# A change to a kernel

A Trainium2 kernel in raw Bass. Each change is traced through the code before it is run; then its result is given, and at the end why.

## The inputs

From the reference program:

~~~python
kernel_name = 'mk_cond_seq_d2_seqx_r2_52c14e'
~~~

The reference program's inputs, by name, type and shape:

~~~text
x: float32 [8, 512, 512]
cond_1024: float32 [8, 512]
L0_cond_g1: float32 [512]
L0_cond_w_ada1: float32 [1024, 512]
L0_cond_b_ada1: float32 [1024]
L0_cond_w_qkv: float32 [1536, 512]
L0_cond_b_qkv: float32 [1536]
L0_cond_w_proj: float32 [512, 512]
L0_cond_b_proj: float32 [512]
L0_cond_g2: float32 [512]
L0_cond_w_ada2: float32 [1024, 512]
L0_cond_b_ada2: float32 [1024]
L0_cond_w_fc1: float32 [2048, 512]
L0_cond_b_fc1: float32 [2048]
L0_cond_w_fc2: float32 [512, 2048]
L0_cond_b_fc2: float32 [512]
L1_cond_norm1_w: float32 [512]
L1_cond_film1_w: float32 [512, 1024]
L1_cond_film1_b: float32 [1024]
L1_cond_q_w: float32 [512, 512]
L1_cond_q_b: float32 [512]
L1_cond_k_w: float32 [512, 512]
L1_cond_k_b: float32 [512]
L1_cond_v_w: float32 [512, 512]
L1_cond_v_b: float32 [512]
L1_cond_proj_w: float32 [512, 512]
L1_cond_proj_b: float32 [512]
L1_cond_norm2_w: float32 [512]
L1_cond_film2_w: float32 [512, 1024]
L1_cond_film2_b: float32 [1024]
L1_cond_mlp_w1: float32 [512, 2048]
L1_cond_mlp_b1: float32 [2048]
L1_cond_mlp_w2: float32 [2048, 512]
L1_cond_mlp_b2: float32 [512]
~~~

## The kernel

This version passes the check below. Parts that the changes do not touch are left out, as marked.

~~~python
from contextlib import ExitStack
import concourse.bass as bass
from concourse import mybir
import numpy as np
ALU = mybir.AluOpType
ACT = mybir.ActivationFunctionType
AX = mybir.AxisListType
F32 = mybir.dt.float32
BF16 = mybir.dt.bfloat16
FP8 = mybir.dt.float8e4
P = 128
B, T, D, H = 8, 512, 512, 16
HD = D // H
FF = 4 * D
TT = T // P
KC = D // P
FC = FF // P
G = P // HD
# ... lines 19 to 23 left out
STACK = 3 * HD
MEMORY = 53120
N_BIAS = 36
MAX_ROWS = 2
# ... lines 28 to 31 left out
UNITS = 2
QK_W, VP_W, W1_W, W2_W = 0, 1, 2, 6
N_UNITS = 10
class Signal:
    def __init__(self, sem, per, start=0):
        self.sem, self.per, self.start = sem, per, start
# ... lines 38 to 47 left out
def by_query_at(c, n):
# ... lines 49 to 54 stand in the diff
    jobs = []
    turn = [0]
    def general(name):
        jobs.append((name, turn[0] % 4))
        turn[0] += 1
    for t in range(TT):
        general(("xq", 0, t))
    general(("scale",))
# ... lines 63 to 74 stand in the diff
            else:
# ... lines 76 to 117 left out
def two_blocks(nc, a, out):
# ... lines 119 to 123 left out
    with ExitStack() as ctx:
# ... lines 125 to 128 left out
        def signal(name, per, start=0):
            return Signal(sem(name), per, start)
# ... lines 131 to 154 left out
        bias_row = fp32(5, D)
        BV0, BP0, BF2, BP1, BM2 = range(5)
# ... lines 157 to 173 left out
        v0 = fp32(TT, D)
# ... lines 175 to 197 left out
        plan0, used0 = plan_banks(block0_jobs())
# ... lines 199 to 212 left out
        film_in = signal("film_in", 1)
# ... lines 214 to 220 stand in the diff
        y_magic = signal("y_magic", 12)
# ... lines 222 to 227 stand in the diff
        parts_out = signal("parts_out", 32 * KC)
# ... lines 229 to 255 left out
        def done(eng, plan, job, i):
            b, n = plan[job]
            eng.wait_ge(free[b].sem, free[b](i, n + 1))
        def all_done(eng, plan, jobs, i, taking=None):
            last = {}
# ... lines 261 to 266 left out
        prep = {name: sem(f"prep_{name}") for name in (
            "const", "abs", "total", "ternary", "turned", "read", "chain", "cond", "cond_turned",
            "cond_copied", "emb", "emb_done", "rows_out", "film_turned", "film_copied", "bias_turned",
            "bias_copied", "split_high", "split_low", "ones_rows", "scales_ready", "join_full",
            "join_hi", "join_small", "joined")}
# ... lines 272 to 278 left out
        piece_out = [sem(f"piece_out{n}") for n in range(UNITS)]
# ... lines 280 to 288 left out
        TERNARY = [("ada1", stage0[:, 0:4096], ada_w[0], 2 * D, D, 4),
# ... lines 290 to 303 left out
        N_PIECES = N_UNITS - W1_W
        plain = [memory[:, first_act + n * 2048:first_act + (n + 1) * 2048].rearrange("p (k n) -> p k n", k=KC)
                 for n in range(4)]
        turned_q, turned_k, turned_v = x1, y1, plain[0]
        value_rows = wide.rearrange("p a n -> p (a n)")[:, 0:KC * P].rearrange("p (k n) -> p k n", k=KC)
        TURN_Q, TURN_K, JOIN_QK, TURN_V, JOIN_VP, SMALL, VALUE_BIAS = 0, 4, 8, 12, 16, 20, 21
        def prep_sync(sp):
            sp.dma_start(cond_c, a["cond_1024"]).then_inc(loaded["cond"], 16)
            def load_ternary(n):
                name, stage, _, rows, cols, _ = TERNARY[n]
# ... lines 314 to 331 left out
            for k, src in enumerate((a["L0_cond_b_qkv"][2 * D:3 * D], a["L0_cond_b_proj"], a["L0_cond_b_fc2"],
                                     a["L1_cond_proj_b"], a["L1_cond_mlp_b2"])):
                sp.dma_start(bias_row[:, k], src.partition_broadcast(P)).then_inc(loaded["rows"], 16)
# ... lines 335 to 337 left out
            sp.dma_start(stage2_v, film[0]).then_inc(loaded["film1"], 16)
# ... lines 339 to 351 left out
        def load_piece(act, n):
            act.dma_start(pieces[n % 2].rearrange("p (k n) -> p k n", k=KC),
                          srcs[n].rearrange("(k p) n -> p k n", p=P)).then_inc(piece_in[n % 2], 16)
        def store_piece(act, n):
            act.wait_ge(prep["split_low"], n + 1)
# ... lines 357 to 363 stand in the diff
                store_piece(act, n - 1)
                if n + 1 < N_PIECES:
                    load_piece(act, n + 1)
        def load_plain(act):
            names = ("L1_cond_q_w", "L1_cond_k_w", "L1_cond_v_w", "L1_cond_proj_w")
            for n, name in enumerate(names):
                act.dma_start(plain[n], a[name].rearrange("(k p) n -> p k n", p=P)).then_inc(join_in[n], 16)
        def join_take(pe, n):
# ... lines 372 to 377 stand in the diff
                pe.wait_ge(prep["join_full"], TURN_K)
            for k in range(KC):
                b = join_take(pe, first + k)
# ... lines 381 to 392 stand in the diff
                                   start=(k == 0), stop=(k == KC - 1))
                mm.then_inc(prep["join_full"], 1)
        def join_small(pe):
            pe.wait_ge(prep["join_small"], 1 + KC)
            b = join_take(pe, SMALL)
            for n, (left, first) in enumerate(((turned_k, 8), (turned_q, 12))):
                for m in range(KC):
                    for k in range(KC):
                        pe.matmul(banks[:, b, 4 * n + m:4 * n + m + 1], left[:, k, m * P:(m + 1) * P],
                                  bias_cols[:, first + k:first + k + 1], start=(k == 0), stop=(k == KC - 1))
            for k in range(KC):
# ... lines 404 to 409 stand in the diff
            mm.then_inc(prep["join_full"], 1)
        def read_weight_act(act, dst, first):
            for k in (0, 2):
# ... lines 413 to 428 stand in the diff
        def store_joined(act, u, first):
            for n in range(2):
                act.wait_ge(join_free[n], first // 2 + 2)
            act.dma_start(weights_d[u], ring[:, u]).then_inc(piece_out[u], 16)
        def join_rows(dve):
            dve.wait_ge(prep["bias_copied"], 1)
            dve.tensor_tensor(bq_times_bk, bias_cols[:, 8:12], bias_cols[:, 12:16], ALU.mult
                              ).then_inc(prep["join_small"], 1)
            for k in range(KC):
                dve.tensor_scalar(value_rows[:, k], ones, bias_cols[:, 16 + k:17 + k], None, ALU.mult
                                  ).then_inc(prep["join_small"], 1)
        def read_small(dve):
            dve.wait_ge(prep["join_full"], SMALL + 1)
# ... lines 442 to 447 left out
            dve.wait_ge(prep["join_full"], VALUE_BIAS + 1)
            dve.tensor_tensor(bias_row[:, BP1], banks[:, 7], bias_row[:, BP1], ALU.add
                              ).then_inc(prep["joined"], 1)
        def split_low(dve, n):
            dve.wait_ge(prep["split_high"], n + 1)
            dve.tensor_tensor(ring[:, n % UNITS, KC * D:2 * KC * D], pieces[n % 2],
                              ring[:, n % UNITS, 0:KC * D], ALU.subtract).then_inc(prep["split_low"], 1)
# ... lines 455 to 460 left out
        def prep_scalar(act):
            def magnitudes(w):
                name, stage, _, rows, cols, which = TERNARY[w]
# ... lines 464 to 466 left out
                act.activation(ring.rearrange("p u n -> p (u n)")[:, 0:rows * cols // P], stage, ACT.Abs,
                               accum_out=abs_w[:, which:which + 1]).then_inc(prep["abs"], 1)
            magnitudes(0)
# ... lines 470 to 476 stand in the diff
            pool.memset(half_neg, -0.5).then_inc(prep["const"], 1)
# ... lines 478 to 548 left out
        def prep_tensor(pe):
# ... lines 550 to 563 left out
            def condition(e):
# ... lines 565 to 571 left out
                for h in range(2):
                    for k in range(KC):
                        left = cond_qT[:, k] if e < 2 else cond_T[:, k]
                        right = (ada_w[e] if e < 2 else film_v)[:, k, h * D:(h + 1) * D]
# ... lines 576 to 622 left out
        def residual_bias0(pool, i, a, t):
            row = bias_row[:, BP0 if a == 0 else BF2]
            pool.wait_ge(y_mul.sem, y_mul(i, a * TT + t + 1))
            pool.tensor_tensor(x0[:, t], (x_next if a == 0 else x0)[:, t], row, ALU.add).then_inc(x0_bias.sem, 1)
        def gain0(dve, i, a, tiles=range(TT)):
            if a == 0:
                dve.wait_ge(x_in.sem, x_in(i, 16 * TT))
            dve.wait_ge(ada_in.sem, ada_in(i, 16 * (a + 1)))
            dve.wait_ge(rstd0_ok.sem, rstd0_ok(i, 2 * a + 2))
            for t in tiles:
                dve.scalar_tensor_tensor(out=y[:, t], in0=(x_next if a == 0 else x0)[:, t],
                                         scalar=rstd0[:, a, t:t + 1], in1=ada[:, 0], op0=ALU.mult,
                                         op1=ALU.mult).then_inc(y_mul.sem, 1)
        def shift0(dve, i, a, tiles=range(TT)):
            for t in tiles:
                dve.wait_ge(y_mul.sem, y_mul(i, a * TT + t + 1))
                dve.tensor_tensor(y[:, t], y[:, t], ada[:, 1], ALU.add).then_inc(y_full.sem, 1)
        def divide0(dve, i):
            done(dve, plan0, ("sumT", KC - 1), i)
            for t in range(TT):
                b = ready(dve, plan0, ("oT", t), i)
                r = sum_inv[:, t].unsqueeze(2).to_broadcast([P, H, HD])
# ... lines 645 to 657 stand in the diff
            dve.wait_ge(amax_ok.sem, amax_ok(i, (c + 1) * TT))
# ... lines 659 to 670 left out
        def whole0(dve, i, c, tiles=range(TT)):
            for t in tiles:
                dve.wait_ge(y_magic.sem, y_magic(i, c * TT + t + 1))
                if c > 0:
                    ready(dve, plan0, ("xq", c - 1, t), i)
                dve.tensor_scalar(y_int[:, t], y[:, t], MAGIC, None,
                                  ALU.subtract).then_inc(y_int_ok.sem, 1)
# ... lines 678 to 703 left out
        def qk_product(pe, i, c, parts="qk"):
            if c == 0:
                all_done(pe, plan0, [("xq", 0, t) for t in range(TT)], i, ("q", 0))
            for a, name in enumerate("qk"):
                if name not in parts:
                    continue
                b = take(pe, plan0, (name, c), i)
                settle(pe)
                for k in range(KC):
                    mm = pe.matmul(banks[:, b], w0_qkv[:, k, a * D + c * P:a * D + (c + 1) * P],
                                   xq[:, k], start=(k == 0), stop=(k == KC - 1))
                mm.then_inc(full[b].sem, 1)
        def qk_scale(dve, i, c, parts="qk"):
# ... lines 717 to 725 left out
        def qk_low(dve, i, c, parts="qk"):
# ... lines 727 to 736 left out
        def qk_high(act, i, c, parts="qk"):
            for a, name in enumerate("qk"):
                if name not in parts:
                    continue
                done(act, plan0, (name, c), i)
                if c > 0:
                    act.wait_ge(parts_out.sem, parts_out(i, 32 * c))
                act.activation(part_hi[:, a], qk_f[:, a], ACT.Identity,
                               bias=bias_cols[:, a * KC + c:a * KC + c + 1]).then_inc(hi_ok.sem, 1)
# ... lines 746 to 751 left out
        def stack_parts(sp, i, c):
# ... lines 753 to 756 left out
            for a, (stack, parts) in enumerate(((q_stack, (0, 1, 0)), (k_stack, (0, 0, 1)))):
                for r, part in enumerate(parts):
# ... lines 759 to 777 stand in the diff
                pe.wait_ge(stacked[c].sem, stacked[c](i, 96))
# ... lines 779 to 805 left out
        def scores_by_key(pe, i, c, n):
            kt, j = divmod(n, G)
# ... lines 808 to 810 left out
            rows = STACK + MAX_ROWS
# ... lines 812 to 828 left out
        def sum_keys(eng, i, c, n):
            e = c * G * TT + n
            kt, j = divmod(n, G)
            done(eng, plan0, ("st", c, n), i)
            if kt == 1:
# ... lines 834 to 837 left out
                eng.tensor_tensor(y[:, j], expo[:, (e - G) % RING], expo[:, e % RING],
                                   ALU.add).then_inc(keysum.sem, 1)
            elif kt > 1:
                eng.wait_ge(keysum.sem, keysum(i, keysum_at(c, n - G)))
                eng.tensor_tensor(y[:, j], y[:, j], expo[:, e % RING], ALU.add).then_inc(keysum.sem, 1)
# ... lines 843 to 848 stand in the diff
                h = (c * G + j) * HD
                mm = pe.matmul(banks[j * HD:(j + 1) * HD, 4], v0[:, kt, h:h + HD], expo[:, e % RING],
                               start=(kt == 0), stop=(kt == TT - 1), tile_position=(0, j * HD))
            mm.then_inc(full[4].sem if kt == TT - 1 else pv_done.sem, 1)
# ... lines 853 to 943 left out
        def whole_hidden(dve, i, t):
            dve.wait_ge(h_magic.sem, h_magic(i, t + 1))
# ... lines 946 to 961 stand in the diff
# ... lines 962 to 968 left out
        def block0_out(dve, i, t):
            b = ready(dve, plan0, ("fc2", t), i)
            dve.wait_ge(x0_bias.sem, x0_bias(i, TT + t + 1))
            dve.scalar_tensor_tensor(out=x0[:, t], in0=banks[:, b], scalar=h_deq[:, t:t + 1],
                                     in1=x0[:, t], op0=ALU.mult, op1=ALU.add).then_inc(free[b].sem, 1)
# ... lines 974 to 998 left out
        def squares1(act, i, a):
            rows, normed = ((x0, y), (x1, y1))[a]
# ... lines 1001 to 1011 left out
        def norm1(dve, i, a, tiles=range(TT)):
            dve.wait_ge(rstd1_ok.sem, rstd1_ok(i, 2 * a + 2))
            rows, normed = ((x0, y), (x1, y1))[a]
# ... lines 1015 to 1019 left out
        def residual_bias1(pool, i, a, t):
# ... lines 1021 to 1025 left out
            pool.tensor_tensor(x1[:, t], x1[:, t], row, ALU.add).then_inc(x1_bias.sem, 1)
# ... lines 1027 to 1035 left out
        def film_full(dve, i, a, c):
            n = a * KC + c
            if c == 0:
                dve.wait_ge(film_in.sem, film_in(i, 1))
            b = ready(dve, *turned_job(a, c), i)
            if n >= 2:
                dve.wait_ge(h1_lo.sem, h1_lo(i, n - 1))
            dve.tensor_scalar(wide[:, n % 2], banks[:, b], film_now[:, 2 * a, c:c + 1],
                              film_now[:, 2 * a + 1, c:c + 1], ALU.mult, ALU.add).then_inc(free[b].sem, 1)
        def film_low(dve, i, a, c):
# ... lines 1046 to 1057 stand in the diff
        def q1(pe, i, c):
            if c == 0:
                pe.wait_ge(h1_lo.sem, h1_lo(i, KC))
            u = unit(pe, i, QK_W)
# ... lines 1062 to 1194 left out
        def fc2_add1(dve, i, g, t):
# ... lines 1196 to 1202 left out
            dve.tensor_tensor(dst[:, t], banks[:, b], src[:, t], ALU.add).then_inc(free[b].sem, 1)
        def store_out(sp, i, t):
            done(sp, plan1, ("fc2", 3, t), i)
            sp.dma_start(out_d[i, :, t], y1[:, t]).then_inc(out_done.sem, 16)
        M = [("fc1", 0, m) for m in range(4)]
# ... lines 1208 to 1226 stand in the diff
            sp.wait_ge(prep["emb"], 4)
            sp.wait_ge(prep["rows_out"], 16)
            def load_x(rows, i):
                for t in range(TT):
                    sp.dma_start(x_next[:, t], rows[i, :, t]).then_inc(x_in.sem, 16)
# ... lines 1232 to 1239 left out
            def both(i, j, ahead):
                units(j, 2, 3)
                if i is not None:
# ... lines 1243 to 1245 left out
                    sp.wait_ge(y_full.sem, y_full(i, TT))
# ... lines 1247 to 1257 left out
                if ahead:
                    ready(sp, plan0, ("oT", TT - 1), i)
# ... lines 1260 to 1266 stand in the diff
                    units(j, N_UNITS, N_UNITS + 1)
# ... lines 1268 to 1275 left out
            for u in range(UNITS):
                sp.wait_ge(piece_out[u], 16 * N_UNITS // UNITS)
# ... lines 1278 to 1285 left out
        def _(pool):
            prep_low(pool)
            def lows1(j, jobs):
                if j is not None:
                    for name, *at in jobs:
                        if name == "fc1":
                            hidden_low(pool, j, *at)
            def both(i, j):
                if i is not None:
                    rstd_of0(pool, i, 0)
# ... lines 1296 to 1306 stand in the diff
                        residual_bias0(pool, i, 0, t)
# ... lines 1308 to 1323 left out
            pool.wait_ge(loaded["rows"], 80)
# ... lines 1325 to 1330 left out
        def _(act):
            prep_scalar(act)
            def highs1(j, jobs):
                if j is not None:
                    for name, *at in jobs:
                        if name in ("q", "v"):
                            qv_high(act, j, "qv".index(name), *at)
                        elif name == "s":
                            exp_1(act, j, *at)
                        elif name == "pT":
                            p_high(act, j, *at)
                        elif name == "fc1":
                            gelu_1(act, j, *at)
                        elif name == "square":
                            squares1(act, j, 1)
                        elif name == "film":
# ... lines 1347 to 1393 stand in the diff
                    if i is not None and c > 0:
                        exponential(act, i, c - 1, n)
                    highs1(j, ACT_AT.get((c, n), []))
# ... lines 1397 to 1401 left out
                    copy_o(act, i, KC - 1)
# ... lines 1403 to 1437 stand in the diff
                        hand_over(act, i, j, t)
# ... lines 1439 to 1448 left out
        def _(dve):
            prep_vector(dve)
            dve.wait_ge(loaded["rows"], 80)
            dve.wait_ge(out_done.sem, out_done.start)
            def lows1(j, jobs):
                if j is not None:
                    for name, *at in jobs:
# ... lines 1456 to 1472 left out
                        elif name == "full":
                            film_full(dve, j, 1, *at)
                        elif name == "low":
# ... lines 1476 to 1524 stand in the diff
                if i is not None:
                    qk_low(dve, i, 0)
                    qk_scale(dve, i, 1)
# ... lines 1528 to 1538 stand in the diff
                    if i is not None:
# ... lines 1540 to 1551 left out
                lows1(j, M[0:1])
                if i is not None:
                    invert_sums(dve, i, KC - 1)
# ... lines 1555 to 1611 stand in the diff
            both(None, B - 1)
        @block.tensor
        def _(pe):
# ... lines 1615 to 1617 left out
            def products1(j, jobs):
                if j is not None:
                    for name, *at in jobs:
                        if name == "q":
                            q1(pe, j, *at)
                        elif name == "v":
                            v1(pe, j, *at)
                        elif name == "r":
                            r_1(pe, j)
                        elif name == "s":
                            s1(pe, j, *at)
                        elif name == "pT":
                            turn_p1(pe, j, *at)
                        elif name == "proj":
                            proj1(pe, j, *at)
                        elif name == "fc1":
                            fc1_1(pe, j, *at)
                        elif name == "fc2":
# ... lines 1636 to 1678 stand in the diff
                        scores_by_key(pe, i, c - 1, n)
# ... lines 1680 to 1691 left out
                if i is not None:
# ... lines 1693 to 1715 stand in the diff
                products1(j, M[29:])
# ... lines 1717 to 1735 left out
~~~

## The check

Each version is built for the chip and then run in the instruction-level simulator with its race detector on. The run must end, and the outputs must be finite and agree with the reference within bounds. A version can fail by a data race, a semaphore race, a deadlock, NaN or inf, wrong values, a read of memory that it has not written, or a refusal by the build. The simulator fills memory that was never written with NaN and refuses most reads of bytes that still belong to an earlier tile.

## Change 1, to the kernel above

~~~diff
--- before.py
+++ after.py
@@ -49,6 +49,7 @@
     q = n if c == 0 else c * HEADS + LEAD + n
     return divmod(q, HEADS) if q < KC * HEADS else None
 LATE_QK = {(0, 5): ("q", 2), (0, 10): ("k", 2), (1, 3): ("q", 3), (1, 6): ("k", 3)}
+V_AT = {(0, 7): (0, 1), (0, 13): (2, 3)}
 SUM_AT, SUMT_AT = 3, 6
 MAX_AT = {(0, 17): 0, **{(c, 10): c for c in range(1, KC)}}
 def block0_jobs():
@@ -63,12 +64,13 @@
     for c in range(2):
         general(("q", c))
         general(("k", c))
-    for t in range(TT):
-        general(("v", t))
     turn[0] = 0
     for c, n in slots():
         if (c, n) in LATE_QK:
             jobs.append((LATE_QK[c, n], 5))
+        if (c, n) in V_AT:
+            for t in V_AT[c, n]:
+                general(("v", t))
         if by_query_at(c, n):
             if c == 0:
                 general(("s", *by_query_at(c, n)))
@@ -214,7 +216,7 @@
         sq0 = signal("sq0", 8)
         rstd0_ok = signal("rstd0_ok", 4)
         y_mul = signal("y_mul", 8)
-        y_full = signal("y_full", 12)
+        y_full = signal("y_full", 8)
         amax_ok = signal("amax_ok", 12)
         q_small = signal("q_small", 6)
         quant_ok = signal("quant_ok", 6)
@@ -222,6 +224,7 @@
         y_int_ok = signal("y_int_ok", 12)
         x0_bias = signal("x0_bias", 8)
         diag_ok = signal("diag_ok", 4)
+        v0_bias = signal("v0_bias", 4)
         hi_ok = signal("hi_ok", 8)
         lo_ok = signal("lo_ok", 8)
         stacked = [signal(f"stacked{c}", 96) for c in range(KC)]
@@ -357,7 +360,8 @@
             act.dma_start(weights_d[W1_W + n], ring[:, n % UNITS]).then_inc(piece_out[n % UNITS], 16)
         def split_high(act, n):
             act.wait_ge(piece_in[n % 2], 16 * (n // 2 + 1))
-            act.wait_ge(piece_out[n % UNITS], 16 * (n // UNITS + 1))
+            if n >= UNITS:
+                act.wait_ge(piece_out[n % UNITS], 16 * (n // UNITS))
             act.activation(ring[:, n % UNITS, 0:KC * D], pieces[n % 2], ACT.Copy
                            ).then_inc(prep["split_high"], 1)
             if n > 0:
@@ -372,6 +376,7 @@
             if n >= 2:
                 pe.wait_ge(join_free[n % 2], n // 2)
             return 6 + n % 2
+        PIECE_AT = {(0, 4): 0, (0, 16): 1, (1, 8): 2, (2, 4): 3, (2, 12): 4, (3, 8): 5, (4, 2): 6, (4, 10): 7}
         def turn_weight(pe, which, first):
             pe.wait_ge(join_in[which], 16)
             if first == TURN_V:
@@ -381,12 +386,12 @@
                 for m in range(KC):
                     mm = pe.transpose(banks[:, b, m * P:(m + 1) * P], plain[which][:, m, k * P:(k + 1) * P], ident)
                 mm.then_inc(prep["join_full"], 1)
-        def join_product(pe, left, right, first):
+        def join_product(pe, left, right, first, rows=range(KC)):
             for n in range(2):
                 pe.wait_ge(join_free[n], first // 2)
             if first == JOIN_VP:
                 pe.wait_ge(join_in[3], 16)
-            for m in range(KC):
+            for m in rows:
                 b = join_take(pe, first + m)
                 for k in range(KC):
                     mm = pe.matmul(banks[:, b], left[:, k, m * P:(m + 1) * P], right[:, k],
@@ -404,6 +409,7 @@
                 mm = pe.matmul(banks[:, b, 8:9], ones, bq_times_bk[:, k:k + 1], start=(k == 0),
                                stop=(k == KC - 1))
             mm.then_inc(prep["join_full"], 1)
+        def join_value_bias(pe):
             b = join_take(pe, VALUE_BIAS)
             for k in range(KC):
                 mm = pe.matmul(banks[:, b], value_rows[:, k], plain[3][:, k], start=(k == 0), stop=(k == KC - 1))
@@ -413,16 +419,18 @@
                 act.wait_ge(prep["join_full"], first + k + 1)
                 act.activation(dst[:, k], banks[:, 6], ACT.Copy).then_inc(join_free[0], 1)
         def read_weight_dve(dve, dst, first):
+            dve.wait_ge(prep["split_low"], N_PIECES)
             for k in (1, 3):
                 dve.wait_ge(prep["join_full"], first + k + 1)
                 dve.tensor_copy(dst[:, k], banks[:, 7]).then_inc(join_free[1], 1)
-        def join_high(act, u, first):
-            for m in range(KC):
+        def join_high(act, u, first, rows=range(KC)):
+            act.wait_ge(piece_out[u], 16 * N_PIECES // UNITS)
+            for m in rows:
                 act.wait_ge(prep["join_full"], first + m + 1)
                 act.activation(ring[:, u, m * D:(m + 1) * D], banks[:, 6 + m % 2], ACT.Copy
                                ).then_inc(prep["join_hi"], 1)
-        def join_low(dve, u, first):
-            for m in range(KC):
+        def join_low(dve, u, first, rows=range(KC)):
+            for m in rows:
                 dve.wait_ge(prep["join_hi"], KC * u + m + 1)
                 dve.tensor_tensor(ring[:, u, (KC + m) * D:(KC + m + 1) * D], banks[:, 6 + m % 2],
                                   ring[:, u, m * D:(m + 1) * D], ALU.subtract).then_inc(join_free[m % 2], 1)
@@ -470,7 +478,6 @@
             for w in range(len(TERNARY) - 1):
                 magnitudes(w + 1)
                 read_turned(act, w)
-            load_plain(act)
         def prep_low(pool):
             pool.memset(ident, 0.0).then_inc(prep["const"], 1)
             pool.memset(ones, 1.0).then_inc(prep["const"], 1)
@@ -645,13 +652,12 @@
                 dve.tensor_tensor(y[:, t].rearrange("p (h d) -> p h d", h=H),
                                   banks[:, b].rearrange("p (h d) -> p h d", h=H), r,
                                   ALU.mult).then_inc(free[b].sem, 1)
-        def value_bias0(dve, i):
-            for t in range(TT):
-                done(dve, plan0, ("oT", t), i)
-                dve.tensor_tensor(y[:, t], y[:, t], bias_row[:, BV0], ALU.add).then_inc(y_full.sem, 1)
         def amax0(dve, i, c, tiles=range(TT)):
             for t in tiles:
-                dve.wait_ge(y_full.sem, y_full(i, c * TT + t + 1))
+                if c == 1:
+                    done(dve, plan0, ("oT", t), i)
+                else:
+                    dve.wait_ge(y_full.sem, y_full(i, c // 2 * TT + t + 1))
                 dve.tensor_reduce(amax[:, c, t:t + 1], y[:, t], AX.X, ALU.max,
                                   apply_absolute_value=True).then_inc(amax_ok.sem, 1)
         def scales0(dve, i, c, w):
@@ -759,19 +765,22 @@
                     sp.dma_start(stack[r * HD:(r + 1) * HD, c % STACKS],
                                  spill[a, part].rearrange("(j p) n -> p j n", j=G)
                                  ).then_inc(stacked[c].sem, 16)
-        def v_product(pe, i):
-            for t in range(TT):
+        def v_product(pe, i, tiles):
+            for t in tiles:
                 b = take(pe, plan0, ("v", t), i)
                 settle(pe)
                 for k in range(KC):
                     mm = pe.matmul(banks[:, b], xq[:, k, t * P:(t + 1) * P], w0_qkv[:, k, 2 * D:3 * D],
                                    start=(k == 0), stop=(k == KC - 1))
                 mm.then_inc(full[b].sem, 1)
-        def v_scale(act, i):
-            for t in range(TT):
+        def v_scale(act, i, tiles):
+            for t in tiles:
                 b = ready(act, plan0, ("v", t), i)
                 act.activation(v0[:, t], banks[:, b], ACT.Copy,
                                scale=deq[:, 0, t:t + 1]).then_inc(free[b].sem, 1)
+        def value_bias0(pool, i, t):
+            done(pool, plan0, ("v", t), i)
+            pool.tensor_tensor(v0[:, t], v0[:, t], bias_row[:, BV0], ALU.add).then_inc(v0_bias.sem, 1)
         def scores_by_query(pe, i, c, n):
             j, t = divmod(n, TT)
             if n == 0:
@@ -843,6 +852,8 @@
         def weigh_values(pe, i, c, kt):
             if kt == 0:
                 take(pe, plan0, ("o", c), i)
+            if c == 0:
+                pe.wait_ge(v0_bias.sem, v0_bias(i, kt + 1))
             for j in range(G):
                 e = c * G * TT + kt * G + j
                 done(pe, plan0, ("st", c, kt * G + j), i)
@@ -946,16 +957,16 @@
             if t > 0:
                 ready(dve, plan0, ("hT", t - 1, 3), i)
             dve.tensor_scalar(hid_int, hid, MAGIC, None, ALU.subtract).then_inc(h_int_ok.sem, 1)
-        def turn_hidden(pe, i, t):
+        def turn_hidden(pe, i, t, parts):
             pe.wait_ge(h_int_ok.sem, h_int_ok(i, t + 1))
-            for n in range(4):
+            for n in parts:
                 b = take(pe, plan0, ("hT", t, n), i)
                 for q in range(4):
                     f = 4 * n + q
                     mm = pe.transpose(bank_bf(b)[:, q], hid_int[:, f * P:(f + 1) * P], ident_bf)
                 mm.then_inc(full[b].sem, 1)
-        def copy_hidden(act, i, t):
-            for n in range(4):
+        def copy_hidden(act, i, t, parts):
+            for n in parts:
                 b = ready(act, plan0, ("hT", t, n), i)
                 act.activation(hid_q[:, 4 * n:4 * n + 4], bank_bf(b), ACT.Copy).then_inc(free[b].sem, 1)
         def fc2_0(pe, i, t):
@@ -1046,12 +1057,6 @@
             n = a * KC + c
             dve.wait_ge(h1_hi.sem, h1_hi(i, n + 1))
             dve.tensor_tensor(act_h[:, 1, c], wide[:, n % 2], act_h[:, 0, c], ALU.subtract).then_inc(h1_lo.sem, 1)
-        def film1(dve, i, a):
-            for c in range(KC + 1):
-                if c < KC:
-                    film_full(dve, i, a, c)
-                if c > 0:
-                    film_low(dve, i, a, c - 1)
         def film_high(act, i, a, c):
             done(act, *turned_job(a, c), i)
             act.activation(act_h[:, 0, c], wide[:, (a * KC + c) % 2], ACT.Copy).then_inc(h1_hi.sem, 1)
@@ -1208,19 +1213,21 @@
         for g in range(1, 5):
             M += [("fc1", g, m) for m in range(4) if g < 4] + [("fc2", g - 1, t) for t in range(TT)]
         Q, V = ([(w, c) for c in range(KC)] for w in "qv")
-        PE_AT = {(0, 2): [("pT", 0), ("s", 2)], (0, 7): [("pT", 1), ("s", 3)], (0, 12): [("pT", 2)],
-                 (0, 14): [("proj", 0)], (0, 18): [("pT", 3)], (0, 20): [("proj", 1)],
-                 (1, 2): [("proj", 2)], (1, 9): [("proj", 3)],
+        PE_AT = {(0, 2): [("s", 1)], (0, 6): [("pT", 0)], (0, 9): [("s", 2)], (0, 12): [("pT", 1)],
+                 (0, 14): [("s", 3)], (0, 16): [("pT", 2)], (0, 18): [("proj", 0)], (0, 20): [("pT", 3)],
+                 (0, 22): [("proj", 1)], (1, 1): [("proj", 2)], (1, 9): [("proj", 3)],
                  **{(2, 4 + 3 * k): [("turn", k)] for k in range(KC)}, (3, 7): [M[0]], (4, 3): [M[1]]}
-        DVE_AT = {(0, 4): [("pT", 0)], (0, 6): [("s", 2)], (0, 9): [("pT", 1)], (0, 11): [("s", 3)],
-                  (0, 14): [("pT", 2)], (0, 17): [("proj", 0)], (0, 20): [("pT", 3)], (0, 23): [("proj", 1)],
-                  (1, 4): [("proj", 2)], (1, 11): [("proj", 3)], (2, 2): [("norm", 0)], (2, 3): [("norm", 1)],
+        DVE_AT = {(0, 4): [("s", 1)], (0, 7): [("pT", 0)], (0, 11): [("s", 2)], (0, 14): [("pT", 1)],
+                  (0, 16): [("s", 3)], (0, 18): [("pT", 2)], (0, 20): [("proj", 0)], (0, 22): [("pT", 3)],
+                  (1, 0): [("proj", 1)], (1, 3): [("proj", 2)], (1, 11): [("proj", 3)],
+                  (2, 2): [("norm", 0)], (2, 3): [("norm", 1)],
                   **{(2, 5 + 3 * k): [("full", k)] for k in range(KC)},
                   **{(2, 6 + 3 * k): [("low", k)] for k in range(KC)}}
-        ACT_AT = {(0, 4): [("pT", 0)], (0, 6): [("s", 2)], (0, 9): [("pT", 1)], (0, 11): [("s", 3)],
-                  (0, 14): [("pT", 2)], (0, 20): [("pT", 3)], (1, 13): [("square",)],
+        ACT_AT = {(0, 4): [("s", 1)], (0, 7): [("pT", 0)], (0, 11): [("s", 2)], (0, 14): [("pT", 1)],
+                  (0, 16): [("s", 3)], (0, 18): [("pT", 2)], (0, 22): [("pT", 3)], (1, 13): [("square",)],
                   **{(2, 6 + 3 * k): [("film", k)] for k in range(KC)}}
-        CUTS = [(12, 13, 15, 16), (16, 17, 19, 20), (20, 21, 22, 23), (23, 24, 25, 26), (26, 27, 27, 27)]
+        CUTS = [(13, 16, 16, 16, 16), (16, 17, 18, 19, 19), (19, 20, 21, 22, 22), (22, 23, 24, 25, 25),
+                (25, 25, 26, 27, 27)]
         @block.sync
         def _(sp):
             prep_sync(sp)
@@ -1260,7 +1267,7 @@
                     load_x(x_d[1:B], i)
                 units(j, 4, 6)
                 if ahead:
-                    sp.wait_ge(y_full.sem, y_full(i, 3 * TT))
+                    sp.wait_ge(y_full.sem, y_full(i, 2 * TT))
                     load_ada(ada_d[1:B], i, 0)
                 units(j, 6, N_UNITS)
                 if i is not None:
@@ -1296,11 +1303,13 @@
                 if j is None:
                     ones_below_keys(pool)
                 if i is not None:
-                    pool.wait_ge(y_int_ok.sem, y_int_ok(i, TT))
+                    pool.wait_ge(diag_ok.sem, diag_ok(i, TT))
                 if j is not None:
                     for t in range(TT):
                         residual_bias1(pool, j, 0, t)
                 if i is not None:
+                    for t in range(TT):
+                        value_bias0(pool, i, t)
                     if j is not None:
                         pool.wait_ge(handed.sem, handed(j, TT))
                     for t in range(TT):
@@ -1347,47 +1356,52 @@
                             film_high(act, j, 1, *at)
             def split(j, n):
                 if j is None:
-                    if n == 0:
+                    split_high(act, n)
+            def join(j, step):
+                if j is None:
+                    if step == "turn q":
+                        store_piece(act, N_PIECES - 1)
                         read_weight_act(act, turned_q, TURN_Q)
+                    elif step == "turn k":
                         read_weight_act(act, turned_k, TURN_K)
-                    elif n == 1:
+                    elif step == "qk":
                         join_high(act, QK_W, JOIN_QK)
                         store_joined(act, QK_W, JOIN_QK)
-                    elif n == 2:
+                    elif step == "turn v":
                         read_weight_act(act, turned_v, TURN_V)
-                    elif n == 3:
-                        join_high(act, VP_W, JOIN_VP)
+                    elif step == "vp first":
+                        join_high(act, VP_W, JOIN_VP, (0, 1))
+                    elif step == "vp last":
+                        join_high(act, VP_W, JOIN_VP, (2, 3))
                         store_joined(act, VP_W, JOIN_VP)
-                    elif n == 4:
-                        act.wait_ge(prep["join_full"], VALUE_BIAS + 1)
-                        load_piece(act, 0)
-                        load_piece(act, 1)
-                    else:
-                        split_high(act, n - 5)
             def both(i, j):
                 if i is not None:
                     squares0(act, i, 0, j)
                 highs1(j, Q[0:1])
                 if j is None:
                     read_turned(act, len(TERNARY) - 1)
-                highs1(j, Q[1:4] + V[0:2])
+                    load_piece(act, 0)
+                    load_piece(act, 1)
+                    load_plain(act)
+                highs1(j, Q[1:4] + V[0:1])
                 if i is not None:
                     round0(act, i, 0)
-                highs1(j, V[2:3])
+                highs1(j, V[1:2])
                 if i is not None:
                     copy_xq(act, i, 0)
                     copy_scales(act, i)
-                split(j, 0)
+                highs1(j, V[2:3])
+                if i is not None:
+                    qk_high(act, i, 0)
                 highs1(j, V[3:4])
                 if i is not None:
-                    qk_high(act, i, 0)
                     qk_high(act, i, 1)
-                    v_scale(act, i)
-                highs1(j, [("s", 0), ("s", 1)])
-                split(j, 1)
+                highs1(j, [("s", 0)])
                 for c, n in slots():
-                    if n == 0:
-                        split(j, 2 + c)
+                    if (c, n) in PIECE_AT:
+                        split(j, PIECE_AT[c, n])
+                    if i is not None and (c, n - 1) in V_AT:
+                        v_scale(act, i, V_AT[c, n - 1])
                     if i is not None and (c, n - 3) in LATE_QK:
                         part, late = LATE_QK[c, n - 3]
                         qk_high(act, i, late, part)
@@ -1403,35 +1417,36 @@
                 highs1(j, M[0:1])
                 if i is not None:
                     copy_sums(act, i, KC - 1)
-                highs1(j, M[1:5])
+                join(j, "turn q")
+                join(j, "turn k")
+                highs1(j, M[1:6])
                 if i is not None:
                     round0(act, i, 1)
-                highs1(j, M[5:7])
+                highs1(j, M[6:8])
                 if i is not None:
                     copy_xq(act, i, 1)
                     squares0(act, i, 1)
-                split(j, 7)
-                highs1(j, M[7:8])
+                join(j, "qk")
+                highs1(j, M[8:9])
                 if i is not None:
                     round0(act, i, 2)
-                highs1(j, M[8:12])
+                highs1(j, M[9:13])
                 if i is not None:
                     copy_xq(act, i, 2)
-                split(j, 8)
-                for t, (m0, m1, m2, m3) in enumerate(CUTS):
-                    if t < 4:
-                        split(j, 9 + t)
+                for t, (m0, m1, m2, m3, m4) in enumerate(CUTS):
                     if i is not None and t < TT:
                         gelu0(act, i, t)
                     highs1(j, M[m0:m1])
                     if i is not None and t > 0:
-                        copy_hidden(act, i, t - 1)
+                        copy_hidden(act, i, t - 1, (0, 1))
                     highs1(j, M[m1:m2])
                     if i is not None and t < TT:
                         round_hidden(act, i, t)
-                    highs1(j, M[m2:m3])
-                if j is None:
-                    store_piece(act, N_PIECES - 1)
+                    if i is not None and t > 0:
+                        copy_hidden(act, i, t - 1, (2, 3))
+                    highs1(j, M[m2:m4])
+                    if t < 3:
+                        join(j, ("turn v", "vp first", "vp last")[t])
                 if i is not None:
                     squares1(act, i, 0)
                     for t in range(2):
@@ -1476,49 +1491,46 @@
                             film_low(dve, j, 1, *at)
             def split(j, n):
                 if j is None:
-                    if n == 0:
+                    split_low(dve, n)
+            def join(j, step):
+                if j is None:
+                    if step == "turn q":
+                        join_rows(dve)
                         read_weight_dve(dve, turned_q, TURN_Q)
+                    elif step == "turn k":
                         read_weight_dve(dve, turned_k, TURN_K)
-                    elif n == 1:
-                        join_low(dve, QK_W, JOIN_QK)
-                        join_rows(dve)
-                    elif n == 2:
+                    elif step in ("qk 0", "qk 1", "qk 2", "qk 3"):
+                        join_low(dve, QK_W, JOIN_QK, (int(step[3]),))
+                    elif step == "turn v":
                         read_weight_dve(dve, turned_v, TURN_V)
-                    elif n == 3:
-                        join_low(dve, VP_W, JOIN_VP)
-                    elif n == 4:
+                    elif step == "vp first":
+                        join_low(dve, VP_W, JOIN_VP, (0, 1))
+                    elif step == "vp last":
+                        join_low(dve, VP_W, JOIN_VP, (2, 3))
+                    elif step == "small":
                         read_small(dve)
-                    else:
-                        split_low(dve, n - 5)
             def both(i, j):
                 if i is not None:
-                    gain0(dve, i, 0, (0, 1))
+                    gain0(dve, i, 0)
                 lows1(j, Q[0:1])
-                if i is not None:
-                    gain0(dve, i, 0, (2, 3))
-                lows1(j, Q[1:2])
                 if i is not None:
                     shift0(dve, i, 0, (0, 1))
                     amax0(dve, i, 0, (0,))
-                lows1(j, Q[2:3])
+                lows1(j, Q[1:2])
                 if i is not None:
                     shift0(dve, i, 0, (2, 3))
                     amax0(dve, i, 0, (1,))
-                lows1(j, Q[3:4])
+                lows1(j, Q[2:3])
                 if i is not None:
                     amax0(dve, i, 0, (2, 3))
                     scales0(dve, i, 0, 0)
-                lows1(j, V[0:1])
+                lows1(j, Q[3:4] + V[0:1])
                 if j is None:
                     copy_film(dve)
                 if i is not None:
-                    whole0(dve, i, 0, (0, 1))
-                lows1(j, V[1:2])
-                if i is not None:
-                    whole0(dve, i, 0, (2, 3))
+                    whole0(dve, i, 0)
                     diagonals(dve, i)
-                lows1(j, V[2:3])
-                split(j, 0)
+                lows1(j, V[1:3])
                 if i is not None:
                     qk_scale(dve, i, 0)
                 lows1(j, V[3:4])
@@ -1528,11 +1540,9 @@
                 lows1(j, [("r",), ("s", 0)])
                 if i is not None:
                     qk_low(dve, i, 1)
-                lows1(j, [("s", 1)])
-                split(j, 1)
                 for c, n in slots():
-                    if n == 0:
-                        split(j, 2 + c)
+                    if (c, n - 1) in PIECE_AT:
+                        split(j, PIECE_AT[c, n - 1])
                     if i is not None and by_query_at(c, n):
                         maxima(dve, i, *by_query_at(c, n))
                     lows1(j, DVE_AT.get((c, n), []))
@@ -1555,57 +1565,71 @@
                 lows1(j, M[1:2])
                 if i is not None:
                     divide0(dve, i)
+                join(j, "turn q")
                 lows1(j, M[2:3])
                 if i is not None:
-                    value_bias0(dve, i)
+                    amax0(dve, i, 1, (0, 1))
+                join(j, "turn k")
                 lows1(j, M[3:4])
                 if i is not None:
-                    amax0(dve, i, 1)
+                    amax0(dve, i, 1, (2, 3))
                     scales0(dve, i, 1, 1)
                 lows1(j, M[4:6])
                 if i is not None:
                     whole0(dve, i, 1)
-                lows1(j, M[6:7])
+                lows1(j, M[6:8])
                 if i is not None:
                     proj_add0(dve, i)
-                lows1(j, M[7:8])
+                lows1(j, M[8:9])
                 if i is not None:
                     gain0(dve, i, 1)
-                split(j, 7)
-                lows1(j, M[8:9])
+                join(j, "qk 0")
+                lows1(j, M[9:10])
                 if i is not None:
                     shift0(dve, i, 1)
-                lows1(j, M[9:10])
+                join(j, "qk 1")
+                lows1(j, M[10:11])
                 if i is not None:
                     amax0(dve, i, 2)
                     scales0(dve, i, 2, 2)
-                lows1(j, M[10:11])
+                join(j, "qk 2")
+                lows1(j, M[11:12])
                 if i is not None:
                     whole0(dve, i, 2)
-                split(j, 8)
-                lows1(j, M[11:12])
-                for t, (m0, m1, m2, m3) in enumerate(CUTS):
-                    if t < 4:
-                        split(j, 9 + t)
+                join(j, "qk 3")
+                lows1(j, M[12:13])
+                for t, (m0, m1, m2, m3, m4) in enumerate(CUTS):
                     if i is not None and t < TT:
                         hidden0(dve, i, t)
                     lows1(j, M[m0:m1])
                     if i is not None and t < TT:
                         hidden_scales(dve, i, t)
                     lows1(j, M[m1:m2])
-                    if i is not None and t > 0:
-                        block0_out(dve, i, t - 1)
                     if i is not None and t < TT:
                         whole_hidden(dve, i, t)
                     lows1(j, M[m2:m3])
+                    if i is not None and t > 0:
+                        block0_out(dve, i, t - 1)
+                    lows1(j, M[m3:m4])
+                    if t < 4:
+                        join(j, ("turn v", "vp first", "vp last", "small")[t])
                 lows1(j, M[27:28])
                 if i is not None:
                     norm1(dve, i, 0)
                     take_film(dve, i)
                 lows1(j, M[28:29])
                 if i is not None:
-                    film1(dve, i, 0)
-                lows1(j, M[29:])
+                    film_full(dve, i, 0, 0)
+                    film_full(dve, i, 0, 1)
+                    film_low(dve, i, 0, 0)
+                    film_full(dve, i, 0, 2)
+                    film_low(dve, i, 0, 1)
+                lows1(j, M[29:30])
+                if i is not None:
+                    film_full(dve, i, 0, 3)
+                    film_low(dve, i, 0, 2)
+                    film_low(dve, i, 0, 3)
+                lows1(j, M[30:])
             both(0, None)
             with dve.Fori(1, B) as i:
                 both(i, i - 1)
@@ -1636,43 +1660,44 @@
                             fc2_1(pe, j, *at)
                         elif name == "turn":
                             turn_y1(pe, j, 1, at)
-            def join(j, n):
+            def join(j, step):
                 if j is None:
-                    if n == 0:
+                    if step == "turn q":
                         turn_weight(pe, 0, TURN_Q)
+                    elif step == "turn k":
                         turn_weight(pe, 1, TURN_K)
-                    elif n == 1:
+                    elif step == "qk":
                         join_product(pe, turned_q, turned_k, JOIN_QK)
-                    elif n == 2:
+                    elif step == "turn v":
                         turn_weight(pe, 2, TURN_V)
-                    elif n == 3:
-                        join_product(pe, turned_v, plain[3], JOIN_VP)
-                    elif n == 4:
+                    elif step == "vp first":
+                        join_product(pe, turned_v, plain[3], JOIN_VP, (0, 1))
+                    elif step == "vp last":
+                        join_product(pe, turned_v, plain[3], JOIN_VP, (2, 3))
+                    elif step == "small":
                         join_small(pe)
+                        join_value_bias(pe)
             def both(i, j):
-                products1(j, Q + V[0:3])
+                products1(j, Q + V[0:2])
                 if i is not None:
                     turn_xq(pe, i, 0)
                     spread_scales(pe, i)
-                join(j, 0)
+                products1(j, V[2:3])
+                if i is not None:
+                    qk_product(pe, i, 0)
                 products1(j, V[3:4])
                 if i is not None:
-                    qk_product(pe, i, 0)
+                    qk_product(pe, i, 1)
                 products1(j, [("r",), ("s", 0)])
-                if i is not None:
-                    qk_product(pe, i, 1)
-                    v_product(pe, i)
-                products1(j, [("s", 1)])
-                join(j, 1)
                 for c, n in slots():
-                    if n == 0:
-                        join(j, 2 + c)
                     products1(j, PE_AT.get((c, n), []))
                     if i is None:
                         continue
                     if (c, n) in LATE_QK:
                         part, late = LATE_QK[c, n]
                         qk_product(pe, i, late, part)
+                    if (c, n) in V_AT:
+                        v_product(pe, i, V_AT[c, n])
                     if by_query_at(c, n):
                         scores_by_query(pe, i, *by_query_at(c, n))
                     if c > 0:
@@ -1693,23 +1718,31 @@
                     sum_rows(pe, i, KC - 1)
                     turn_o(pe, i)
                     turn_sums(pe, i, KC - 1)
-                products1(j, M[2:7])
+                join(j, "turn q")
+                join(j, "turn k")
+                products1(j, M[2:8])
                 if i is not None:
                     turn_xq(pe, i, 1)
                     proj0(pe, i)
-                products1(j, M[7:12])
+                join(j, "qk")
+                products1(j, M[8:13])
                 if i is not None:
                     turn_xq(pe, i, 2)
-                for t, (m0, m1, m2, m3) in enumerate(CUTS):
+                for t, (m0, m1, m2, m3, m4) in enumerate(CUTS):
                     if i is not None and t < TT:
                         fc1_0(pe, i, t)
                     products1(j, M[m0:m1])
                     if i is not None and t > 0:
-                        turn_hidden(pe, i, t - 1)
+                        turn_hidden(pe, i, t - 1, (0, 1))
                     products1(j, M[m1:m2])
                     if i is not None and t > 0:
+                        turn_hidden(pe, i, t - 1, (2, 3))
+                    products1(j, M[m2:m3])
+                    if i is not None and t > 0:
                         fc2_0(pe, i, t - 1)
-                    products1(j, M[m2:m3])
+                    products1(j, M[m3:m4])
+                    if t < 4:
+                        join(j, ("turn v", "vp first", "vp last", "small")[t])
                 products1(j, M[27:29])
                 if i is not None:
                     turn_y1(pe, i, 0)
~~~

### Trace

1. Hunks in order.
- `V_AT` moves the block-0 `v` jobs into slots (0,7) and (0,13).
- `y_full` drops to 8 per trip, and `v0_bias` (4) is new.
- `split_high` now waits on `piece_out` only for n >= 2. `PIECE_AT` places the eight pieces.
- `join_product`, `join_high` and `join_low` take `rows`. `join_value_bias` is split off, and `read_weight_dve` and `join_high` gain a wait.
- `load_plain` moves out of `prep_scalar`.
- `value_bias0` moves to pool and onto `v0`. `weigh_values` waits for it, and `amax0` c=1 waits on `oT`.
- `turn_hidden` and `copy_hidden` take `parts`. `film1` is unrolled.
- The `PE_AT`, `DVE_AT`, `ACT_AT` and `CUTS` schedules change.
- The SP `y_full` wait becomes 2*TT, and pool waits on `diag_ok`.
- ACT, DVE and PE run pieces first, then joins by named step through banks 6 and 7.

2. `y_full` counts. `shift0` runs for a=0 and a=1, four increments each, so 8 per trip. `amax0` uses `c // 2 * TT + t + 1`: c=0 gives 1..4 and c=2 gives 5..8. SP waits for `2 * TT` = 8. These agree.

3. Value bias. Does PE read `v0` before the bias is in it? Pool waits `done(pool, plan0, ("v", t), i)`, which is the ACT write of `v0[:, t]`, then increments `v0_bias`. `weigh_values` at c=0 waits `v0_bias(i, kt + 1)`. Later c follow on the same in-order PE queue. The biased rows have a producer and a wait. Softmax weights summing to 1 after `divide0` make the bias on v equal to a bias on the output.

4. `piece_out` counts. N_PIECES = 10 - 2 = 8. Pieces 0 and 1 do not wait. Piece 2 waits 16 on semaphore 0, which is piece 0's store. Piece 7 waits 16*3 = 48 on semaphore 1, the stores of 1, 3 and 5. `join_high` waits 16*8//2 = 64, four stores per slot, and `store_joined` brings it to 80. SP's wait is 16*10//2 = 80. These agree.

5. Piece buffers. `load_piece(act, n + 1)` follows `store_piece(act, n - 1)`, which waits `split_low` >= n. For n=1, piece 2 replaces piece 0 after both readers are finished. For n=7 no load remains. The last store is at "turn q", where `split_low` >= 8 needs DVE's split at slot (4,11), before DVE's own "turn q". The addresses of `pieces` are in omitted lines. The new `split_low` waits cover a possible overlap with `turned_q` and `turned_k`.

6. Turn steps. PE job n uses bank `6 + n % 2` and waits `join_free[n % 2]` >= n // 2. TURN_Q job 2 needs ACT's first read, and job 3 needs DVE's first read after `divide0`. PE has already issued `turn_o` and `turn_sums` by then, so `divide0` can finish. After TURN_K both `join_free` values are 4. DVE's "turn k" follows `amax0` of tiles 0 and 1, which depends only on its own `divide0`. No cycle appears here.

7. Step "qk", PE. `join_product(..., JOIN_QK)` waits both `join_free` >= 8//2 = 4, which is met. Jobs 8 and 9 go out. Job 10 (bank 6) needs `join_free[0]` >= 5, the DVE `join_low` of m=0. Job 11 (bank 7) needs `join_free[1]` >= 5, the `join_low` of m=1.

8. Step "qk", DVE. "qk 0" stands after `gain0(dve, i, 1)`, "qk 1" after `shift0(dve, i, 1)`, "qk 2" after `amax0` and `scales0` of c=2, and "qk 3" after `whole0(dve, i, 2)`. `gain0` needs `rstd0_ok`, whose source `squares0(act, i, 1)` is issued before ACT's join. m=0 and m=1 are therefore released.

9. Step "qk", ACT. The order is `squares0(act, i, 1)`, `join(j, "qk")`, then `round0(act, i, 2)`. Inside the join, `join_high` takes m=0..3. Its m=3 needs `join_full` >= 12, and PE reaches that after "qk 1". Next comes `store_joined(act, QK_W, JOIN_QK)`, which runs `act.wait_ge(join_free[n], first // 2 + 2)` for both n, so 8//2 + 2 = 6.

10. Can `join_free[1]` reach 6 while ACT waits there? Its increments are two from TURN_Q, two from TURN_K, one from `join_low` m=1 and one from `join_low` m=3. Jobs 13 and up cannot add to it, as they come later on every queue. The sixth is m=3, in DVE's "qk 3". `join_free[0]` reaches 6 at "qk 2", which is possible if `scales0` needs nothing later from ACT.

11. What does DVE need before "qk 3"? `whole0(dve, i, 2)` begins with `dve.wait_ge(y_magic.sem, y_magic(i, c * TT + t + 1))`, so 2*4 + 1 = 9 on the first trip. The 12 counts per trip match three rounding passes of four tiles: `round0(act, i, 0)`, `(i, 1)` and `(i, 2)`. The body of `round0` is omitted, but it is the named rounding stage between `scales0` and the MAGIC subtraction. It parallels `round_hidden(act, ...)` before `whole_hidden`. Counts 9..12 belong to c=2, and ACT issues that pass only after `join(j, "qk")`.

12. Cycle in `both(0, None)`, with i=0 and j=None: ACT sits at `join_free[1]` >= 6, for DVE's "qk 3". DVE sits at `y_magic` >= 9, for ACT's `round0(act, 0, 2)`. That pass is behind ACT's own blocked wait. The Trainium skill states that the ScalarE queue is strict FIFO and that an engine has one instruction stream, so nothing can pass the wait. PE stops as well in `turn_xq(pe, i, 2)`. Neither `free` nor pool supplies the missing increments in the printed lines. In the old order `split(j, 1)` ran `join_low` for all four rows with no `whole0` between, so this edge is new.

13. Remaining places. "vp first" uses rows 0 and 1 on all three engines. "vp last" needs `join_free` >= 10, from `join_low` rows 2 and 3 in the same step, with no ACT product between. SMALL and VALUE_BIAS give `join_full` 21 and 22, matching `read_small`. These are sound but are never reached.

14. Weighing. The ACT/DVE cycle depends on program order alone and is met on every schedule of the first trip, before any output is stored. Its one inferred link is that `round0` raises `y_magic`, and names and counts support it strongly. Possible overlaps of `plain`, `wide` and `pieces` in omitted lines rank below it. The forecast is a hang in the prologue at the store of the joined q-k weights.

Verdict before the run: it deadlocks (chance of passing: 4 in 100).

### Result

The version deadlocked.

~~~text
DeadlockException: Deadlock detected!
simulate(): machine quiescent with 7 timeline(s) still parked — deadlock:
  Core 0: ACT waits for DVE, DVE waits for ACT.
  The program has branches, so an instruction said to be still to come may never run.
  Core 0: ACT is stuck at I-1696 (DMACopy, kernel.py:440): join_free1 (Sem193) is 5 and must be >= 6. DVE I-3514 (TensorTensor, kernel.py:435) would add 1, but comes 8 instructions after I-3502, where DVE is stuck; 4 more instructions would add to it.
  Core 0: DVE is stuck at I-3502 (EventSemaphore, just before kernel.py:682): y_magic (Sem126) is 8 and must be >= 9. ACT I-1698 (Activation, kernel.py:675) would add 1, but comes 1 instruction after I-1696, where ACT is stuck; 15 more instructions would add to it.
  Core 0: PL is stuck at I-678 (TensorTensor, kernel.py:1020): sq1 (Sem153) is 0 and must be >= 4. ACT I-1800 (Activation, kernel.py:1016) would add 1, but comes 56 instructions after I-1696, where ACT is stuck; 15 more instructions would add to it.
  Core 0: PE is stuck at I-6148 (EventSemaphore, just before kernel.py:689): y_int_ok (Sem127) is 8 and must be >= 9. DVE I-3503 (TensorScalarPtr, kernel.py:682) would add 1, but comes 1 instruction after I-3502, where DVE is stuck; 15 more instructions would add to it.
  Core 0: SP is stuck at I-164 (EventSemaphore, just before kernel.py:997): piece_out0 (Sem216) is 64 and must be >= 80. ACT I-1696 (DMACopy, kernel.py:440) would add 16, but ACT is stuck at it.
~~~

## Trying a fix

Steps 10 to 12 found this cycle: ACT's I-1696 needs `join_free1` 6 and has 5; DVE's I-3502 needs `y_magic` 9 and has 8. The repair puts "qk 3" before `whole0(dve, i, 2)`, keeping ACT's store wait. "vp last" needs no later ACT pass.

~~~diff
--- before.py
+++ after.py
@@ -1594,8 +1594,8 @@
                     scales0(dve, i, 2, 2)
                 join(j, "qk 2")
+                join(j, "qk 3")
                 lows1(j, M[11:12])
                 if i is not None:
                     whole0(dve, i, 2)
-                join(j, "qk 3")
                 lows1(j, M[12:13])
                 for t, (m0, m1, m2, m3, m4) in enumerate(CUTS):
~~~

`join_low` of m=3 needs only `join_hi` 4, which ACT raises before its store wait. Then `join_free` reaches 6 on both banks, the store goes out and `round0(act, i, 2)` can feed `whole0`. No count changes. The risk is a second fault hidden behind the hang: the "turn v" and "vp" steps, memory shared by `plain` and `wide`, or the new schedule in the loop. The printed counts there agree, so a pass is likelier than not. Chance of passing: 77 in 100.

The patched version passed the check.

The run confirms that the cycle is gone and that the steps behind it, "turn v" to "small", now finish; it was not run on a chip. The patch cures the fault, with no wait or count changed. It gives up only the place of "qk 3" behind `whole0(dve, i, 2)`, so rows 2 and 3 are no longer parted by that stage in the prologue. No hunk of the change was tested alone.

## Why change 1 failed

The deciding rule comes from the code and the message: a wait blocks everything later on its engine, so the increment that it needs must not stand behind work that the blocked engine feeds only later. The Trainium skill's architecture page gives each engine its own instruction stream, synchronized only through semaphores, so a chip would hang too (not run).

In the earlier kernel the same `store_joined` was safe, because DVE's `split(j, 1)` ran `join_low` for all four rows in one call.

The trace in hindsight. The forecast was right, and steps 9 to 12 decided it. The piece counts 16, 48, 64 and 80 hold, as do 10, 21 and 22. Step 11 rested on the left-out body of `round0`; the message settles it, since it names ACT I-1698, one instruction after I-1696, as adding to `y_magic`. Step 8's link from `squares0` to `rstd0_ok` also lay in left-out lines, and DVE did get past it. Step 1 is wrong to have PE run pieces: in the printed lines only ACT and DVE do, through `split_high` and `split_low`, and PE takes part only in the joins. The steps that step 13 called sound but not reached are reached in the patched version, and it passed. The buffer overlaps of steps 5 and 14 were left as doubts; the deadlock does not settle them, but the patched version ran to the end with the race detector on and passed.

To carry over. When one engine's block of work is split and interleaved with other stages while its partner engine keeps the block whole, check every wait in the whole block: the increment it needs must not stand behind a stage that the waiting engine feeds only later.
